# A change to a kernel

A Trainium2 kernel in raw Bass. Each change is traced through the code before it is run; then its result is given, and at the end why.

## The inputs

The reference program's inputs, by name, type and shape:

~~~text
L0_attn_x: float32 [4, 512, 512]
L0_attn_wq: float32 [512, 4096]
L0_attn_wk: float32 [512, 1024]
L0_attn_wv: float32 [512, 1024]
L0_attn_wo: float32 [4096, 512]
L0_ffn_weight: float32 [512, 512]
L0_ffn_scale_param: float32 [512]
L0_c: float32 [4, 512]
L0_wmod: float32 [512, 3072]
L1_attn_Wq: float32 [512, 512]
L1_attn_bq: float32 [512]
L1_attn_Wk: float32 [512, 512]
L1_attn_bk: float32 [512]
L1_attn_Wv: float32 [512, 512]
L1_attn_bv: float32 [512]
L1_attn_Wo: float32 [512, 512]
L1_attn_bo: float32 [512]
L1_ffn_route_w: float32 [8, 512]
L1_ffn_A: float32 [8, 16, 512]
L1_ffn_Bw: float32 [8, 512, 16]
L1_c: float32 [4, 512]
L1_wmod: float32 [512, 3072]
~~~

## The kernel

This version passes the check below. Parts that the changes do not touch are left out, as marked.

~~~python
from contextlib import ExitStack
import numpy as np
import concourse.bass as bass
from concourse import mybir
F32 = mybir.dt.float32
F32R = mybir.dt.float32r
BF16 = mybir.dt.bfloat16
I32 = mybir.dt.int32
ALU = mybir.AluOpType
ACT = mybir.ActivationFunctionType
AX = mybir.AxisListType
P = 128
B, T, D = 4, 512, 512
KT = D // P
HB = 2
NT = HB * T // P
TT = T // P
# ... lines 18 to 26 left out
LANES = 32
# ... lines 28 to 80 left out
class QkvWeights:
# ... lines 82 to 94 left out
    def his(self, act):
        act.wait_ge(self.b_came, 48)
        for i in QKV_ORDER:
            act.wait_ge(self.came[i], 16)
            for k in range(KT):
                self.nc.scalar.copy(self.wh[:, i, k], self.raw[:, i, k]).then_inc(self.hi, 1)
# ... lines 101 to 148 left out
class GroupWeights:
# ... lines 150 to 171 left out
    def split_hi(self, what, i):
        raw, hi, lo = self.parts(what, i)
        return self.nc.scalar.copy(hi, raw)
    def split_lo(self, what, i, engine=None):
# ... lines 176 to 178 left out
def stage_first(nc, held, a, half, weights):
    with Stage(nc, f"ln{half}") as st:
# ... lines 181 to 186 left out
        pT = [st.ps(f"pT{i}", [P, T]) for i in range(HB * KT)]
        stat_done, newton = st.sem("stat_done"), st.sem("newton")
        xn_done, turned, scaled = (st.sem(n) for n in ("xn_done", "turned", "scaled"))
# ... lines 190 to 195 left out
        if half == 0:
            cT, ec = st.sb("cT", [P, KT, 2 * B]), st.sb("ec", [P, KT, 2 * B])
            wm = [st.sb(f"wm{i}", [P, KT, D]) for i in range(2)]
            pM = pT[HB * KT - 2:]
            kept = [st.sb(f"kept{i}", [P, D]) for i in range(2)]
            summed = pT[HB * KT - 3][:, 0:2 * KT * B].rearrange("p (i m b) -> p i m b", i=2, b=B)
# ... lines 202 to 208 left out
        with nc.Block() as block:
# ... lines 210 to 291 left out
            def _(pe):
                def turn(b):
                    for j in range(TT):
                        pe.wait_ge(xn_done, b * TT + j + 1)
                        for k in range(KT):
                            mm = pe.transpose(pT[b * KT + k][:, j * P:(j + 1) * P], xn[:, b * TT + j, k * P:(k + 1) * P],
                                              held.ident)
                    mm.then_inc(turned, 1)
                if half == 0:
                    pe.wait_ge(ident_in, 16)
                    pe.wait_ge(silu_done, 1)
                    for i in range(2):
                        pe.wait_ge(wm_in[i], 16)
                        for k in range(KT):
                            mm = pe.matmul(pM[i][k * LANES:(k + 1) * LANES, :], held.silu[:, k, 0, :], wm[i][:, k, :], start=True, stop=True)
                        mm.then_inc(mod_full, 1)
                turn(0)
                if half == 0:
                    for i in range(2):
                        pe.wait_ge(mod_kept, i + 1)
                        for m in range(KT):
                            mm = pe.matmul(summed[:, i, m], kept[i][:, m * P:(m + 1) * P], held.pick, start=True, stop=True)
                        mm.then_inc(mod_summed, 1)
                    pe.wait_ge(mod_done, 2)
                turn(1)
            @block.scalar
            def _(act):
# ... lines 319 to 331 left out
                if half == 0:
                    for i in range(2):
                        act.wait_ge(mod_full, i + 1)
                        nc.scalar.copy(kept[i][:], pM[i][:]).then_inc(mod_kept, 1)
                for b in range(HB):
                    act.wait_ge(turned, b + 1)
                    if half == 0 and b == 0:
                        act.wait_ge(mod_done, 2)
                    for k in range(KT):
                        i = b * KT + k
                        nc.scalar.activation(hf[:, i, :], pT[i][:], ACT.Identity,
                                             bias=held.modh[:, 0, 0, k, b:b + 1],
                                             scale=held.modh[:, 0, 1, k, b:b + 1]).then_inc(scaled, 1)
                    for k in range(KT):
                        act.wait_ge(scaled, b * KT + k + 1)
                        nc.scalar.copy(hh[:, k, b * T:(b + 1) * T], hf[:, b * KT + k, :]).then_inc(act_hi, 1)
# ... lines 348 to 351 left out
NH = UNITS * R0
KEYS_AT = [None] + [R0 * (u - 1) + (u > 1) for u in range(1, UNITS)]
VALUES_AT = [None] + [R0 * (u - 1) + 2 for u in range(1, UNITS)]
STEP_KINDS = [[(kind, at.index(n)) for kind, at in (("K", KEYS_AT), ("V", VALUES_AT)) if n in at]
              + [("Q", n + 2)] * (n + 2 < NH) for n in range(NH)]
STEP_KINDS[0].reverse()
PROJ = [("K", 0), ("Q", 0), ("V", 0), ("Q", 1)] + [p for step in STEP_KINDS for p in step]
STEP_PROJ = [[PROJ.index(p) for p in step] for step in STEP_KINDS]
ROPE = [e for e, (kind, _) in enumerate(PROJ) if kind != "V"]
# ... lines 361 to 369 left out
def weight_splits():
# ... lines 371 to 373 left out
    for gr in range(GB - 1):
        n0 = 2 * R0 * gr
        used = lambda kind, i: PROJ.index((kind, i))
        at[n0 + 2].append(("kv", 0, gr + 1, used("K", 2 * gr + 1)))
# ... lines 378 to 380 left out
        for i in range(R0):
            at[n0 + 8 + i].append(("o", i, gr + 1, 4 * (4 * gr + 2 + i // 2) + 3))
    return at
SPLITS = weight_splits()
SPLIT_LIST = [s for step in SPLITS for s in step]
LATER = [(0, 2), (0, 5), (1, 2), (1, 5), (0, 3), (0, 4), (1, 0), (1, 1), (1, 3), (1, 4)]
NGATE = 4
LATER_AT = 55
STEP_OF = [0] * 4 + [n for n, step in enumerate(STEP_PROJ) for e in step]
def stage_groups(nc, held, a, wts, half):
    QS = HD ** -0.5
    with Stage(nc, f"gqa{half}") as st:
        hh, hl, x, y = held.hh, held.hl, held.x, held.y
        kh = [st.sb(f"kh{b}", [P, T], F32R) for b in range(2)]
        kl = [st.sb(f"kl{b}", [P, T], F32R) for b in range(2)]
        vt = held.gate[:, 0, :]
        vh = [st.sb(f"vh{b}", [P, T], F32R) for b in range(2)]
        vl = [st.sb(f"vl{b}", [P, T], F32R) for b in range(2)]
        qh = [st.sb(f"qh{i}", [P, T], F32R) for i in range(2)]
        ql = [st.sb(f"ql{i}", [P, T], F32R) for i in range(2)]
        rot = [x[:, TT + i, :] for i in range(2)]
        full = [x[:, TT + 2 + i, :] for i in range(2)]
        prob = [st.sb(f"prob{i}", [P, 10 * P]) for i in range(2)]
        pth, ptl = st.sb("pth", [P, 2, 10 * P], F32R), st.sb("ptl", [P, 2, 10 * P], F32R)
        oh = [st.sb(f"oh{i}", [P, 2, T], F32R) for i in range(2)]
        ol = [st.sb(f"ol{i}", [P, 2, T], F32R) for i in range(2)]
        nmax = [st.sb(f"nmax{i}", [P, TT]) for i in range(2)]
        den = [st.sb(f"den{i}", [P, TT]) for i in range(2)]
        rden = [st.sb(f"rden{i}", [P, TT]) for i in range(2)]
        pj = st.ps("pj", [P, T])
# ... lines 411 to 416 stand in the diff
        rotated, cosed = st.sem("rotated"), st.sem("cosed")
        v_out, v_turned, v_hi, v_lo = st.sem("v_out"), st.sem("v_turned"), st.sem("v_hi"), st.sem("v_lo")
        sined, roped, rope_hi, rope_lo = st.sem("sined"), st.sem("roped"), st.sem("rope_hi"), st.sem("rope_lo")
        s_full, max_done, exp_done = st.sem("s_full"), st.sem("max_done"), st.sem("exp_done")
        recip, normed = st.sem("recip"), st.sem("normed")
        pt_full, pt_hi, pt_lo = st.sem("pt_full"), st.sem("pt_hi"), st.sem("pt_lo")
        o_full, o_hi, o_lo = st.sem("o_full"), st.sem("o_hi"), st.sem("o_lo")
        w_full, w_added = st.sem("w_full"), st.sem("w_added")
        w_hi, w_lo = st.sem("w_hi"), st.sem("w_lo")
        x_back = st.sem("x_back")
        chunk_in, chunk_full, chunk_kept, chunk_summed, chunk_left = (st.sem(n) for n in (
            "chunk_in", "chunk_full", "chunk_kept", "chunk_summed", "chunk_left"))
        gate_step, gate_turned, gate_left = st.sem("gate_step"), st.sem("gate_turned"), st.sem("gate_left")
        sign_in, scale_step = st.sem("sign_in"), st.sem("scale_step")
        rows_out, gate_in = st.sem("rows_out"), st.sem("gate_in")
        later = LATER if half == 0 else []
        if later:
            gT = st.sb("gT", [P, NGATE, B, KT])
            NG = NGATE * B * KT
            gwork = st.sb("gwork", [P, 2 * NG])
            gabs, gsgn = gwork[:, 0:NG], gwork[:, NG:]
            kept = [wts.raw_kv[:, i].rearrange("p k n -> p (k n)") for i in range(2)]
            grow = gwork[0:NG, :]
            sp_scale, row_scale = st.sb("sp_scale", [P, KT]), st.sb("row_scale", [P, KT])
        bank = [pj] * len(PROJ)
        bank[1], bank[2], bank[4] = pO, pW, pW
        NTILES = NH // 2 * TT
        first_gated, first_new, first_stat, newton = (st.sem(n) for n in ("first_gated", "first_new", "first_stat", "newton"))
        stats = st.sb("stats", [P, TT, 6])
        var, half_var, step = (st.sb(n, [P, TT]) for n in ("var", "half_var", "step"))
        NEWTON = 3
        FIRST_ADDED = NTILES - 2 * TT
        def wbank(d):
            return pO if d % TT == 1 or d == NTILES - 1 else pW
        def split_no(what, i, group):
# ... lines 452 to 459 stand in the diff
            @block.sync
            def _(sp):
                wts.load_o(sp, wo_in, 0)
                if later:
                    sp.dma_start(sp_scale[:], a["scale_param"]).then_inc(sign_in, 16)
                for i in range(GB - 1):
                    if i:
                        sp.wait_ge(w_lo, last_split(("q", "kv"), i))
                    wts.load_qkv(sp, qkv_in, i + 1)
                    sp.wait_ge(w_lo, last_split(("o",), i))
                    wts.load_o(sp, wo_in, i + 1)
                sp.wait_ge(w_lo, last_split(("q", "kv"), GB - 1))
                if not later:
                    sp.wait_ge(v_turned, UNITS)
                    load_gates(sp, held, a, 0, half, gate_in)
                for j, (l, c) in enumerate(later):
                    if j == 6:
                        sp.wait_ge(w_lo, last_split(("o",), GB - 1))
                        sp.dma_start(wts.raw_o[:], a["w_sign"].rearrange("(k p) n -> p k n", p=P)).then_inc(sign_in, 16)
                    if j:
                        sp.wait_ge(chunk_full, j)
                    sp.dma_start(wts.raw_q[:], a["wmod0" if l == 0 else "wmod1"][:, c * D:(c + 1) * D].rearrange("(k p) n -> p k n", p=P)
                                 ).then_inc(chunk_in, 16)
                    if j == 7:
                        sp.wait_ge(rows_out, 16)
                        sp.wait_ge(v_turned, UNITS)
                        load_gates(sp, held, a, 0, half, gate_in)
                    if j == 6:
                        sp.wait_ge(gate_left, 1)
                        sp.dma_start(a["gates"].rearrange("g b (m p) -> (g b m) p", p=P), grow).then_inc(rows_out, 16)
# ... lines 490 to 496 left out
            def _(pe):
                def free(e):
                    kind, i = PROJ[e]
                    if kind == "V":
                        pe.wait_ge(v_out, i + 1)
                    else:
                        pe.wait_ge(cosed, ROPE.index(e) + 1)
                def project(e):
                    kind, i = PROJ[e]
# ... lines 506 to 516 left out
                    for k in range(KT):
# ... lines 518 to 523 left out
                        for wp, hp in ((wh, hh), (wh, hl), (wl, hh)):
                            mm = pe.matmul(bank[e][:], wp, hp[:, k, t], start=(n == 0), stop=(n == 3 * KT - 1))
                            n += 1
                    mm.then_inc(proj_full, 1)
                def turn_values(u):
                    pe.wait_ge(v_out, u + 1)
                    if u:
                        pe.wait_ge(pt_lo, 3 * (R0 * u - 2) + 2)
                    for j in range(TT):
                        mm = pe.transpose(pT[1][:, j * P:(j + 1) * P], vt[:, j * P:(j + 1) * P], held.ident)
                    mm.then_inc(v_turned, 1)
                def scores(n):
                    u, r = n // R0, n % 2
                    q, k = PROJ.index(("Q", n)), PROJ.index(("K", u))
                    def part(i, parts):
                        s, c = S_AT[i]
                        t, wide = slice(i * P, (i + 1) * P), max((i + 1) * P, NARROW)
                        for m in parts:
                            qp, kp = ((qh, kh), (qh, kl), (ql, kh))[m]
                            mm = pe.matmul(pS[s][:, c:c + wide], qp[r][:, t], kp[u % 2][:, 0:wide], start=(m == 0), stop=(m == 2))
                        return mm
                    def drained(s):
                        if n:
                            pe.wait_ge(max_done, 4 * (n - 1) + S_MAXES[s])
                    pe.wait_ge(rope_hi, ROPE.index(q) + 1)
                    pe.wait_ge(rope_lo, ROPE.index(k) + 1)
                    drained(0)
                    part(1, (0, 1))
                    drained(1)
                    part(0, (0, 1))
                    pe.wait_ge(rope_lo, ROPE.index(q) + 1)
                    part(1, (2,)).then_inc(s_full, 1)
                    part(0, (2,))
                    part(2, (0, 1, 2)).then_inc(s_full, 1)
                    drained(2)
                    if n >= 3:
                        pe.wait_ge(o_lo, (n - 1) // 2 * 2)
                    part(3, (0, 1, 2)).then_inc(s_full, 1)
                def turn(n, jobs):
# ... lines 563 to 570 stand in the diff
                            pe.wait_ge(v_lo, 1)
# ... lines 572 to 578 stand in the diff
                    u, m, last = 2 * p // R0, 0, 3 * len(blocks) - 1
                    for j, chunk, at, src, w in blocks:
                        pe.wait_ge(pt_lo, 3 * (2 * p + 1) + chunk + 1)
                        v = slice(j * P, (j + 1) * P)
                        for vp, pp in ((vh, pth), (vh, ptl), (vl, pth)):
                            mm = pe.matmul(out[:, :, at:at + w], vp[u % 2][:, v], pp[:, :, src:src + w], start=(m == 0), stop=(m == last))
                            m += 1
                    mm.then_inc(o_full, 1)
                def weigh_early(p):
                    if p == 0:
# ... lines 589 to 594 stand in the diff
                    pe.wait_ge(max_done, 4 * min(2 * p + 3, NH))
                    weigh(p, late, [(0, 0, 0, PT_OFF[0] + 2 * P, 2 * P), (1, 1, 0, PT_OFF[1] + P, 2 * P),
                                    (2, 2, 0, PT_OFF[2], 2 * P), (3, 2, P, PT_OFF[3], P)])
                def out_proj(d):
                    pair, i = d // TT, d % TT
                    if d == 0:
                        free(4)
# ... lines 602 to 607 stand in the diff
                    t = slice(i * P, (i + 1) * P)
                    m = 0
                    for h in (2 * pair, 2 * pair + 1):
                        for op, wp in ((oh, wts.oh), (oh, wts.ol), (ol, wts.oh)):
                            mm = pe.matmul(wbank(d)[:], op[pair % 2][:, h % 2, t], wp[:, h % R0, :], start=(m == 0), stop=(m == 5))
                            m += 1
                    mm.then_inc(w_full, 1)
                def modulate(j):
                    n = LATER_AT + j
                    if j < len(later):
                        free(max(e for e in range(len(PROJ)) if bank[e] is pj and STEP_OF[e] <= n))
                        if j:
                            pe.wait_ge(chunk_kept, j)
                        pe.wait_ge(chunk_in, 16 * (j + 1))
                        for k in range(KT):
                            mm = pe.matmul(pj[k * LANES:(k + 1) * LANES, :], held.silu[:, k, later[j][0], :], wts.raw_q[:, k, :],
                                           start=True, stop=True)
                        mm.then_inc(chunk_full, 1)
                    if j:
                        pe.wait_ge(chunk_kept, j)
                        pe.wait_ge(pt_lo, 3 * min(n, NH - 1) + 3)
                        if j > 1:
                            pe.wait_ge(chunk_left, j - 1)
                        if j == NGATE + 1:
                            pe.wait_ge(gate_step, 5)
                            pe.transpose(pT[0][0:NGATE * B * KT, T - P:], gT[:].rearrange("p g b m -> p (g b m)"), held.ident).then_inc(gate_turned, 1)
                        for m in range(KT):
                            mm = pe.matmul(pT[0][:, m * B:(m + 1) * B], kept[(j - 1) % 2][:, m * P:(m + 1) * P], held.pick, start=True, stop=True)
                        mm.then_inc(chunk_summed, 1)
                for e in range(4):
                    project(e)
                turn_values(0)
                scores(0)
                for n in range(NH):
                    if n == 0:
# ... lines 643 to 659 stand in the diff
                    if n % 2 == 0:
                        if p:
                            out_proj(TT * (p - 1))
                            out_proj(TT * (p - 1) + 1)
                        if later and n >= LATER_AT:
                            modulate(n - LATER_AT)
                        if p:
                            out_proj(TT * (p - 1) + 2)
                    else:
                        weigh_early(p)
                        if p:
                            out_proj(TT * (p - 1) + 3)
                        weigh_late(p)
                        if later and n >= LATER_AT:
                            modulate(n - LATER_AT)
                for d in range(NTILES - TT, NTILES):
                    if later and d % 2:
                        modulate(len(later) - (NTILES - 1 - d) // 2)
                    out_proj(d)
            @block.scalar
            def _(act):
                def leave(e):
                    kind, i = PROJ[e]
                    act.wait_ge(proj_full, e + 1)
                    if kind == "V":
                        if i:
                            act.wait_ge(v_turned, i)
                        nc.scalar.copy(vt[:], bank[e][:]).then_inc(v_out, 1)
                        return
                    r = ROPE.index(e)
                    if r >= 2:
                        act.wait_ge(rope_lo, r - 1)
                    scale = QS if kind == "Q" else 1.0
                    nc.scalar.mul(rot[r % 2][0:64, :], bank[e][64:128, :], scale).then_inc(rotated, 1)
                    nc.scalar.mul(rot[r % 2][64:128, :], bank[e][0:64, :], scale).then_inc(rotated, 1)
                def value_his(u):
                    act.wait_ge(v_turned, u + 1)
                    if u >= 2:
                        act.wait_ge(o_full, R0 * (u - 1))
                    nc.scalar.copy(vh[u % 2][:], pT[1][:]).then_inc(v_hi, 1)
                def exps(n):
                    r = n % 2
                    for s, tiles in enumerate(S_OF):
                        act.wait_ge(max_done, 4 * n + S_MAXES[s])
                        if n >= 2 and s == 0:
                            act.wait_ge(recip, n - 1)
                        for i in tiles:
                            p = prob[r][:, P_OFF[i]:P_OFF[i] + (i + 1) * P]
                            ins = nc.scalar.activation(p, p, ACT.Exp, scale=-1.0,
                                                       bias=nmax[r][:, i:i + 1], accum_out=den[r][:, i:i + 1])
                        ins.then_inc(exp_done, 1)
                def pt_his(n, ks):
                    for k in ks:
                        act.wait_ge(pt_full, 3 * n + k + 1)
# ... lines 714 to 720 stand in the diff
                        act.wait_ge(w_full, TT * (p - 1))
                    nc.scalar.copy(oh[p % 2][:, :, part * HALF_T:(part + 1) * HALF_T], (early, late)[part]).then_inc(o_hi, 1)
                def keep(j):
                    act.wait_ge(chunk_full, j + 1)
                    if j >= 2:
                        act.wait_ge(chunk_summed, j - 1)
                    nc.scalar.copy(kept[j % 2], pj[:]).then_inc(chunk_kept, 1)
                def weight_his(n):
                    for what, i, group, user in SPLITS[n]:
                        if what != "o":
                            act.wait_ge(qkv_in, 32 * group)
                            act.wait_ge(proj_full, user + 1)
                        else:
                            act.wait_ge(wo_in, 16 * (group + 1))
                            if user is not None:
                                act.wait_ge(w_full, user + 1)
                        wts.split_hi(what, i).then_inc(w_hi, 1)
                for e in range(4):
                    leave(e)
                value_his(0)
                exps(0)
                for n in range(NH):
# ... lines 743 to 749 stand in the diff
                        exps(n + 1)
                    if n == NH - 2:
# ... lines 752 to 763 stand in the diff
                        if 0 <= n - LATER_AT < len(later):
                            keep(n - LATER_AT)
                        weight_his(n)
                    else:
                        output_hi(n // 2, 0)
                        weight_his(n)
                        output_hi(n // 2, 1)
                        if 0 <= n - LATER_AT < len(later):
                            keep(n - LATER_AT)
                for j in range(NH - LATER_AT, len(later)):
                    keep(j)
            @block.vector
            def _(dve):
                def leave(e):
                    kind, i = PROJ[e]
                    if kind == "V":
                        return
                    r = ROPE.index(e)
                    dve.wait_ge(rotated, 2 * r + 2)
                    scale = QS if kind == "Q" else 1.0
                    nc.vector.scalar_tensor_tensor(full[r % 2][:], bank[e][:], scale, held.cosT, ALU.mult,
                                                   ALU.mult).then_inc(cosed, 1)
                def value_los(u):
                    dve.wait_ge(v_hi, u + 1)
                    nc.vector.tensor_tensor(vl[u % 2][:], pT[1][:], vh[u % 2][:].bitcast(F32), ALU.subtract).then_inc(v_lo, 1)
                def rope_parts(e):
                    kind, i = PROJ[e]
                    if kind == "V":
                        return
                    r = ROPE.index(e)
                    dve.wait_ge(roped, r + 1)
                    if kind == "Q" and i >= 2:
                        dve.wait_ge(s_full, 3 * (i - 1))
                    if kind == "K" and i >= 2:
                        dve.wait_ge(s_full, 3 * R0 * (i - 1))
                    dst = kh[i % 2] if kind == "K" else qh[i % 2]
                    nc.vector.tensor_copy(dst[:], full[r % 2][:]).then_inc(rope_hi, 1)
                def maxes(n):
                    r = n % 2
                    if n >= 2:
                        dve.wait_ge(exp_done, 3 * (n - 1))
                        dve.wait_ge(pt_full, 3 * (n - 1))
                    for s, tiles in enumerate(S_OF):
                        dve.wait_ge(s_full, 3 * n + s + 1)
                        for i in tiles:
                            w, c = (i + 1) * P, S_AT[i][1]
                            nc.vector.tensor_tensor_reduce(prob[r][:, P_OFF[i]:P_OFF[i] + w], pS[s][:, c:c + w],
                                                           held.mask[:, T - w:T], -1.0, LARGEST, ALU.add, ALU.min,
                                                           nmax[r][:, i:i + 1]).then_inc(max_done, 1)
                def pt_los(n, ks):
# ... lines 814 to 820 stand in the diff
                    t = slice(part * HALF_T, (part + 1) * HALF_T)
                    nc.vector.tensor_tensor(ol[p % 2][:, :, t], (early, late)[part], oh[p % 2][:, :, t].bitcast(F32),
                                            ALU.subtract).then_inc(o_lo, 1)
                def norms(n):
                    dve.wait_ge(exp_done, 3 * n + 3)
                    nc.vector.reciprocal(rden[n % 2][:], den[n % 2][:]).then_inc(recip, 1)
                    dve.wait_ge(recip, n + 1)
                    for i in range(TT):
                        p = prob[n % 2][:, P_OFF[i]:P_OFF[i] + (i + 1) * P]
                        ins = nc.vector.tensor_scalar(p, p, rden[n % 2][:, i:i + 1], None, ALU.mult)
                    ins.then_inc(normed, 1)
                def add(d):
                    dve.wait_ge(w_full, d + 1)
                    if d >= TT:
                        dve.wait_ge(w_added, d - TT + 1)
                    j = (d // (2 * TT)) % HB * TT + d % TT
                    nc.vector.tensor_tensor(y[:, j, :], wbank(d)[:], y[:, j, :], ALU.add).then_inc(w_added, 1)
                links = [0]
                def link(ins):
                    links[0] += 1
                    ins.then_inc(newton, 1)
                    dve.wait_ge(newton, links[0])
                def first_residual(j):
                    dve.wait_ge(first_gated, j + 1)
                    nc.vector.tensor_tensor(held.x[:, j, :], held.x[:, j, :], y[:, j, :], ALU.add).then_inc(first_new, 1)
                    dve.wait_ge(first_new, j + 1)
                    nc.vector.bn_stats(stats[:, j, :], held.x[:, j, :]).then_inc(first_stat, 1)
                def first_norm():
                    for j in range(TT):
                        dve.wait_ge(first_stat, j + 1)
# ... lines 851 to 862 left out
                def modulation(j):
                    l, c = later[j]
                    dve.wait_ge(chunk_summed, j + 1)
                    got = pT[0][:, 0:KT * B].rearrange("p (m b) -> p m b", b=B)
                    if j == NGATE:
                        dve.wait_ge(gate_turned, 1)
                        nc.vector.tensor_copy(grow, pT[0][0:NGATE * B * KT, T - P:]).then_inc(gate_left, 1)
                    if j < NGATE:
                        nc.vector.tensor_copy(gT[:, j].rearrange("p b m -> p m b"), got).then_inc(chunk_left, 1)
                    else:
                        ci = (0, 1, 3, 4).index(c)
                        nc.vector.tensor_scalar(held.modT[:, l, ci], got, float(ci % 2), None, ALU.add).then_inc(chunk_left, 1)
                    if j == NGATE - 1:
                        g = gT[:].rearrange("p g b m -> p (g b m)")
                        dve.wait_ge(chunk_left, NGATE)
                        nc.vector.scalar_tensor_tensor(gabs, g, -1.0, g, ALU.mult, ALU.max).then_inc(gate_step, 1)
                        nc.vector.tensor_scalar(gsgn, g, 0.0, 2.0, ALU.is_ge, ALU.mult).then_inc(gate_step, 1)
                        dve.wait_ge(gate_step, 2)
                        nc.vector.tensor_scalar_max(gabs, gabs, 0.25).then_inc(gate_step, 1)
                        nc.vector.tensor_scalar_add(gsgn, gsgn, -1.0).then_inc(gate_step, 1)
                        dve.wait_ge(gate_step, 4)
                        nc.vector.tensor_tensor(g, gabs, gsgn, ALU.mult).then_inc(gate_step, 1)
                def sign_scale():
                    dve.wait_ge(sign_in, 32)
                    nc.vector.tensor_reduce(row_scale[:], wts.raw_o[:], AX.X, ALU.add, apply_absolute_value=True).then_inc(scale_step, 1)
                    dve.wait_ge(scale_step, 1)
                    nc.vector.tensor_scalar(row_scale[:], row_scale[:], 1.0 / D, 1e-8, ALU.mult, ALU.max).then_inc(scale_step, 1)
                    dve.wait_ge(scale_step, 2)
                    nc.vector.tensor_tensor(row_scale[:], row_scale[:], sp_scale[:], ALU.mult).then_inc(scale_step, 1)
                leave(0)
                leave(1)
                rope_parts(0)
                rope_parts(1)
                leave(3)
                value_los(0)
                rope_parts(3)
                maxes(0)
                norms(0)
                for n in range(NH):
# ... lines 902 to 908 stand in the diff
                        maxes(n + 1)
                    for e in step_e(n, 1):
                        rope_parts(e)
                    if n == 0:
                        rope_parts(STEP_PROJ[0][0])
                    if n + 1 < NH:
# ... lines 915 to 926 stand in the diff
                        value_los(n // R0 + 1)
                    p = n // 2
                    if n % 2:
                        output_lo(p, 0)
                    if p:
                        add(TT * (p - 1) + 3 * (n % 2))
                    for e in step_e(n, 0) if n else STEP_PROJ[0][1:]:
                        rope_parts(e)
                    if n % 2:
                        output_lo(p, 1)
                    elif p:
                        add(TT * (p - 1) + 1)
                    if later and n > LATER_AT:
                        modulation(n - LATER_AT - 1)
                        if n == NH - 2:
                            sign_scale()
                    if n % 2 == 0 and p:
                        add(TT * (p - 1) + 2)
                    if n == NH - 2:
                        first_residual(0)
                        first_residual(1)
                first_norm()
                for d in range(NTILES - TT, NTILES):
                    if later and d % 2:
                        modulation(len(later) - 1 - (NTILES - 1 - d) // 2)
                    add(d)
            @block.gpsimd
            def _(pool):
                def rope(e):
                    kind, i = PROJ[e]
# ... lines 957 to 962 left out
                    pool.wait_ge(cosed, r + 1)
                    nc.gpsimd.tensor_tensor(full[r % 2][:], full[r % 2][:], rot[r % 2][:], ALU.add).then_inc(roped, 1)
                def rope_lo_part(e):
                    kind, i = PROJ[e]
# ... lines 967 to 970 left out
                    hi, lo = (kh[i % 2], kl[i % 2]) if kind == "K" else (qh[i % 2], ql[i % 2])
# ... lines 972 to 988 left out
                pool.wait_ge(w_added, FIRST_ADDED)
# ... lines 990 to 992 left out
def stage_middle(nc, held, a, hf, signs, qkv, gates, later, kd0, half):
    with Stage(nc, f"mid{half}") as st:
# ... lines 995 to 1002 left out
        pT = [st.ps(f"pT{k}", [P, T]) for k in range(KT)]
# ... lines 1004 to 1006 left out
        xn_done, turned, scaled, h_hi, h_lo = (st.sem(n) for n in ("xn_done", "turned", "scaled", "h_hi", "h_lo"))
# ... lines 1008 to 1035 left out
        def item_bank(n):
            return pT[n % KT] if n < NI or n // KT == NI // KT + 1 else pF[n % KT]
        with nc.Block() as block:
# ... lines 1039 to 1065 left out
            def _(pool):
# ... lines 1067 to 1093 left out
                pool.wait_ge(turned, 2 * HB)
# ... lines 1095 to 1187 left out
            def _(pe):
                def turn(i):
                    b = batch(i)
                    into = pT
                    if i == LAST:
                        into = pF
                        pe.wait_ge(z_done, NT)
                    elif i:
                        pe.wait_ge(scaled, i * KT)
                    for j in range(TT):
                        if i == LAST:
                            pe.wait_ge(last_xn, j + 1)
                        else:
                            pe.wait_ge(xn_done, i * TT + j + 1)
                        for k in range(KT):
                            mm = pe.transpose(into[k][:, j * P:(j + 1) * P], y[:, b * TT + j, k * P:(k + 1) * P], held.ident)
                    mm.then_inc(turned, 1)
                def signed(j):
# ... lines 1206 to 1209 left out
                    for k in range(KT):
                        mm = pe.matmul(pF[j % 4][:], hf[j // TT][:, k, j % TT * P:(j % TT + 1) * P], sgn[:, k, :],
                                       start=(k == 0), stop=(k == KT - 1))
                    mm.then_inc(full, 1)
                def project(n):
# ... lines 1215 to 1219 left out
                    elif n >= NI + 4:
                        pe.wait_ge(left, n - 7)
                    c = slice(m * P, (m + 1) * P)
                    for k in range(KT):
# ... lines 1224 to 1227 left out
                        for i, (wp, hp) in enumerate(((wh, hh), (wh, hl), (wl, hh))):
                            mm = pe.matmul(item_bank(n)[:], wp[:, w, k, c], hp[:, k, b * T:(b + 1) * T],
                                           start=(k == 0 and i == 0), stop=(k == KT - 1 and i == 2))
                    mm.then_inc(p_full, 1)
                turn(0)
                signed(0)
                signed(1)
                turn(1)
                for j in range(2, NT):
                    signed(j)
                turn(2)
                for n in range(N):
                    if n == TURN:
                        turn(3)
                    project(n)
            @block.scalar
            def _(act):
                def features(i):
# ... lines 1246 to 1252 left out
                    act.wait_ge(turned, i + 1)
# ... lines 1254 to 1256 left out
                    for k in range(KT):
# ... lines 1258 to 1260 left out
                        nc.scalar.activation(hf[b if i < HB else 0][:, k], (pF if i == LAST else pT)[k][:], ACT.Identity, **by).then_inc(scaled, 1)
                        if i == HB:
                            nc.scalar.activation(hh[:, k, t], pT[k][:], ACT.Identity, **by).then_inc(h_hi, 1)
# ... lines 1264 to 1290 left out
VW = D1 + 1
UB = 4
LU = LO // UB
LC = 4
# ... lines 1295 to 1301 left out
def stage_heads_and_finish(nc, held, a, kd0, out, ws, gates, half):
    with Stage(nc, f"tail{half}") as st:
        NR, NS, NO, NK, NV = 4, 2, 3, 4, 3
# ... lines 1305 to 1325 left out
        pOf = [st.ps(f"pO{i}", [P, D]) for i in range(NO)]
        pO = [p[:, 0:LC * 4 * VW].rearrange("p (l r x) -> p l r x", l=LC, r=4) for p in pOf]
# ... lines 1328 to 1334 left out
        s_full, copied, top_done, shifted, exp_done, masked, turned = (st.sem(n) for n in (
            "s_full", "copied", "top_done", "shifted", "exp_done", "masked", "turned"))
# ... lines 1337 to 1356 left out
        def wait_bank(pe, kind, j):
            n = users.index((kind, j)) - 8
            if n < 0:
                if n >= NS - 8 + len(pG):
                    pe.wait_ge(o_left, CHUNKS)
                elif n >= len(pG) - 8:
# ... lines 1363 to 1396 left out
        with nc.Block() as block:
# ... lines 1398 to 1427 left out
            def _(pe):
                def scores(c):
# ... lines 1430 to 1434 left out
                    for l in range(LC):
                        for r in range(4):
                            mm = pe.matmul(pS[c % NS][32 * r:32 * r + 32, 4 * l:4 * l + 4, :],
                                           qq[u % NK // 2][rows(u), l0 + l, r * H1:(r + 1) * H1],
                                           kd[u % NK // 2][rows(u), :, 4 * (l0 + l) + r, :], start=True, stop=True)
                    mm.then_inc(s_full, 1)
                def weigh(c):
# ... lines 1442 to 1444 left out
                    pe.wait_ge(turned, c + 1)
                    if c >= NO:
                        pe.wait_ge(o_left, c - NO + 1)
                    for l in range(LC):
                        for j in range(4):
                            mm = pe.matmul(pO[c % NO][32 * j:32 * j + 32, l], pt[c % NR][:, 4 * l + j, :],
                                           bd[u % NV][:, :, :, s0 + 4 * l + j], start=True, stop=True)
                    mm.then_inc(pv_full, 1)
                def project(j):
                    pe.wait_ge(at_in[j // TT][j % TT], 64)
                    wait_bank(pe, "o", j)
                    for k in range(KT):
                        mm = pe.matmul(bank("o", j)[:], at[:, k, j * P:(j + 1) * P], out.w[:, k, :],
                                       start=(k == 0), stop=(k == KT - 1))
                    mm.then_inc(p_full, 1)
                def turn(j):
                    pe.wait_ge(xn_done, j + 1)
                    wait_bank(pe, "t", j)
                    for k in range(KT):
                        mm = pe.transpose(bank("t", j)[:, k * P:(k + 1) * P], xn[:, j % TT, k * P:(k + 1) * P], held.ident)
                    mm.then_inc(x_turned, 1)
                def down(j):
                    pe.wait_ge(scaled, KT * (j + 1))
                    wait_bank(pe, "a", j)
                    for k in range(KT):
                        mm = pe.matmul(bank("a", j)[:, 0:NA], hf[:, j % TT, k], ws.wA[:, k, :],
                                       start=(k == 0), stop=(k == KT - 1))
                    mm.then_inc(a_full, 1)
                def turn_weights(g):
                    pe.wait_ge(routed, g + 1)
                    wait_bank(pe, "w", g)
                    for j in groups[g]:
                        mm = pe.transpose(bank("w", g)[:, j % TT * P:(j % TT + 1) * P], wt[:, j % TT, :], held.ident)
                    mm.then_inc(w_turned, 1)
# ... lines 1479 to 1489 left out
                turn(0)
                turn(1)
                turn(2)
                down(0)
                turn(3)
# ... lines 1495 to 1498 left out
                turn(4)
                turn(5)
# ... lines 1501 to 1507 left out
                turn(6)
                turn(7)
# ... lines 1510 to 1517 left out
            def _(act):
# ... lines 1519 to 1529 left out
                def lowered(j):
# ... lines 1531 to 1533 left out
                    nc.scalar.copy(hs[:, j % TT, :], bank("a", j)[:, 0:NA]).then_inc(a_left, 1)
                def weights_left(g):
# ... lines 1536 to 1539 left out
                    nc.scalar.copy(wtT[:, c], bank("w", g)[:, c]).then_inc(w_left, 1)
                load_scores(act, 1)
                zeros = held.mask[:, 0:P].rearrange("p (o x) -> p o x", o=1).to_broadcast([P, 4 * LU, P])
                nc.scalar.copy(kd[1][:].rearrange("p j (s r) g -> p (j s) (r g)", r=4), zeros).then_inc(k_zeroed, 1)
                for c in range(CHUNKS + 1):
                    if c < CHUNKS:
# ... lines 1546 to 1548 left out
                        nc.scalar.copy(sc[c % NR][:], pS[c % NS][:]).then_inc(copied, 1)
# ... lines 1550 to 1574 left out
            def _(dve):
# ... lines 1576 to 1594 left out
                def transpose(c):
                    dve.wait_ge(masked, c + 1)
                    if c >= NR:
                        dve.wait_ge(pv_full, c - NR + 1)
                    nc.vector.transpose(pt[c % NR][:].rearrange("p t h -> p (t h)"),
                                        prob[c % NR][:].rearrange("p t h -> p (t h)")).then_inc(turned, 1)
                def output(c):
                    b, l0 = c // HALF, c % HALF * LC
                    dve.wait_ge(pv_full, c + 1)
                    nc.vector.reciprocal(rden[c % 2][:], pO[c % NO][:, :, :, D1:]).then_inc(recip, 1)
                    dve.wait_ge(recip, c + 1)
                    nc.vector.tensor_tensor(o[b][:, :, :, l0:l0 + LC].rearrange("p x j l -> p l j x"), pO[c % NO][:, :, :, 0:D1],
# ... lines 1607 to 1690 left out
            def _(pool):
# ... lines 1692 to 1697 left out
                for c in range(CHUNKS):
                    pool.wait_ge(top_done, c + 1)
                    if c >= NR:
                        pool.wait_ge(turned, c - NR + 1)
# ... lines 1702 to 1706 left out
def build(nc, a):
    with ExitStack() as ctx:
# ... lines 1709 to 1725 left out
        for half in range(B // HB):
# ... lines 1727 to 1734 left out
            with ExitStack() as octx:
# ... lines 1736 to 1738 left out
                with ExitStack() as qctx:
                    features(qctx, f"second{half}")
                    qkv = QkvWeights(qctx, nc, a, half)
                    with ExitStack() as sctx:
                        hf = [sctx.enter_context(nc.sbuf_tensor(f"mid{half}_hf{b}", [P, KT, T], F32)) for b in range(HB)]
# ... lines 1744 to 1778 left out
~~~

## The check

Each version is built for the chip and then run in the instruction-level simulator with its race detector on. The run must end, and the outputs must be finite and agree with the reference within bounds. A version can fail by a data race, a semaphore race, a deadlock, NaN or inf, wrong values, a read of memory that it has not written, or a refusal by the build. The simulator fills memory that was never written with NaN and refuses most reads of bytes that still belong to an earlier tile.

## Change 1, to the kernel above

~~~diff
--- before.py
+++ after.py
@@ -411,6 +411,7 @@
         pS = [st.ps(f"pS{i}", [P, T]) for i in range(3)]
         pT = [st.ps(f"pT{i}", [P, T]) for i in range(2)]
         pO, pW = st.ps("pO", [P, T]), st.ps("pW", [P, D])
+        turned = (pT[0], pT[1], pO)
         early, late = (p[:].rearrange("p (h t) -> p h t", h=2) for p in (pO, pS[2]))
         qkv_in, wo_in = st.sem("qkv_in"), st.sem("wo_in")
         proj_full = st.sem("proj_full")
@@ -452,8 +453,6 @@
             return next(n for n, s in enumerate(SPLIT_LIST) if s[:3] == (what, i, group)) + 1
         def last_split(kinds, group):
             return max(n for n, s in enumerate(SPLIT_LIST) if s[0] in kinds and s[2] == group) + 1
-        def key_step(n):
-            return any(PROJ[e][0] == "K" for e in step_e(n, 1))
         def step_e(n, slot):
             return [e for e in STEP_PROJ[n] if n and (PROJ[e][0] == "Q") == (slot == 0)]
         with nc.Block() as block:
@@ -563,8 +562,14 @@
                     for k, js in jobs:
                         if k == 0 and later and n > LATER_AT + 1:
                             pe.wait_ge(chunk_left, n - LATER_AT - 1)
-                        if 3 * n + k >= 2:
-                            pe.wait_ge(pt_lo, (3 * n, 3 * n - 1, 3 * n + 1)[k])
+                        if k < 2 and n:
+                            pe.wait_ge(pt_lo, 3 * n - 2 + k)
+                        elif k == 2 and n < 2:
+                            pe.wait_ge(cosed, 2)
+                        elif k == 2 and n % 2:
+                            pe.wait_ge(w_added, TT * (n // 2 - 1) + 2)
+                        elif k == 2:
+                            pe.wait_ge(o_lo, n - 1)
                         if k == 1 and n % R0 == R0 - 1 and n + 1 < NH:
                             pe.wait_ge(v_lo, n // R0 + 2)
                         if k == 1 and n == 0:
@@ -572,7 +577,7 @@
                         for j in js:
                             for i in range(j, TT):
                                 c = PT_OFF[j] - PT_CHUNK[k][0] + (i - j) * P
-                                mm = pe.transpose(pT[k % 2][:, c:c + P],
+                                mm = pe.transpose(turned[k][:, c:c + P],
                                                   prob[n % 2][:, P_OFF[i] + j * P:P_OFF[i] + (j + 1) * P], held.ident)
                         mm.then_inc(pt_full, 1)
                 def weigh(p, out, blocks):
@@ -589,6 +594,7 @@
                         pe.wait_ge(cosed, 2)
                     else:
                         pe.wait_ge(w_added, TT * (p - 1) + 2)
+                    pe.wait_ge(pt_lo, 3 * (2 * p + 2))
                     pe.wait_ge(v_lo, 2 * p // R0 + 1)
                     weigh(p, early, [(0, 0, 0, PT_OFF[0], 2 * P), (1, 1, P, PT_OFF[1], P)])
                 def weigh_late(p):
@@ -602,6 +608,8 @@
                     if i == 0:
                         pe.wait_ge(o_lo, 2 * pair + 2)
                         pe.wait_ge(w_lo, split_no("o", (2 * pair + 1) % R0, pair // (R0 * HB // 2)))
+                    if i == 1 and d < NTILES - TT:
+                        pe.wait_ge(pt_lo, 3 * (2 * pair + 3))
                     before = [f for f in range(max(0, d - TT), d) if wbank(f) is wbank(d)]
                     if before:
                         pe.wait_ge(w_added, before[-1] + 1)
@@ -643,17 +651,13 @@
                         for e in STEP_PROJ[0]:
                             project(e)
                     pe.wait_ge(normed, n + 1)
-                    turn(n, ((0, (0,)), (1, (1,))))
+                    turn(n, ((0, (0,)), (1, (1,)), (2, (2, 3))))
                     for e in step_e(n, 1):
                         project(e)
                     if n + 1 < NH:
                         scores(n + 1)
-                    if key_step(n):
-                        turn(n, ((2, (2, 3)),))
                     for e in step_e(n, 0):
                         project(e)
-                    if not key_step(n):
-                        turn(n, ((2, (2, 3)),))
                     if n % R0 == 2 and n // R0 + 1 < UNITS:
                         turn_values(n // R0 + 1)
                     p = n // 2
@@ -714,7 +718,7 @@
                         if n >= 2:
                             act.wait_ge(o_full, n // 2 * 2)
                         c, w = PT_CHUNK[k]
-                        nc.scalar.copy(pth[:, n % 2, c:c + w], pT[k % 2][:, 0:w]).then_inc(pt_hi, 1)
+                        nc.scalar.copy(pth[:, n % 2, c:c + w], turned[k][:, 0:w]).then_inc(pt_hi, 1)
                 def output_hi(p, part):
                     act.wait_ge(o_full, 2 * p + part + 1)
                     if p >= 2:
@@ -743,7 +747,7 @@
                     if n == 0:
                         for e in STEP_PROJ[0]:
                             leave(e)
-                    pt_his(n, (0, 1))
+                    pt_his(n, (0, 1, 2))
                     for e in step_e(n, 1):
                         leave(e)
                     if n + 1 < NH:
@@ -752,12 +756,8 @@
                         act.wait_ge(rope_lo, len(ROPE))
                         act.dma_start(x[:, TT:2 * TT, :], a["x"][(half * HB + 1) * T:(half * HB + 2) * T, :].rearrange("(j p) d -> p j d", p=P)
                                       ).then_inc(x_back, 16)
-                    if key_step(n):
-                        pt_his(n, (2,))
                     for e in step_e(n, 0):
                         leave(e)
-                    if not key_step(n):
-                        pt_his(n, (2,))
                     if n % R0 == 2 and n // R0 + 1 < UNITS:
                         value_his(n // R0 + 1)
                     if n % 2 == 0:
@@ -814,7 +814,7 @@
                     for k in ks:
                         dve.wait_ge(pt_hi, 3 * n + k + 1)
                         c, w = PT_CHUNK[k]
-                        nc.vector.tensor_tensor(ptl[:, n % 2, c:c + w], pT[k % 2][:, 0:w], pth[:, n % 2, c:c + w].bitcast(F32),
+                        nc.vector.tensor_tensor(ptl[:, n % 2, c:c + w], turned[k][:, 0:w], pth[:, n % 2, c:c + w].bitcast(F32),
                                                 ALU.subtract).then_inc(pt_lo, 1)
                 def output_lo(p, part):
                     dve.wait_ge(o_hi, 2 * p + part + 1)
@@ -902,7 +902,7 @@
                     if n == 0:
                         for e in STEP_PROJ[0]:
                             leave(e)
-                    pt_los(n, (0, 1))
+                    pt_los(n, (0, 1, 2))
                     for e in step_e(n, 1):
                         leave(e)
                     if n + 1 < NH:
@@ -915,12 +915,8 @@
                         norms(n + 1)
                     if n == NH - 1:
                         first_residual(2)
-                    if key_step(n):
-                        pt_los(n, (2,))
                     for e in step_e(n, 0):
                         leave(e)
-                    if not key_step(n):
-                        pt_los(n, (2,))
                     if n == NH - 1:
                         first_residual(3)
                     if n % R0 == 2 and n // R0 + 1 < UNITS:
~~~

### Trace

1. The hunks in order.
- `turned = (pT[0], pT[1], pO)` names a bank for each chunk.
- `key_step` is deleted.
- In `turn`, the waits for k = 0, 1, 2 are rewritten, and chunk 2 is written to pO instead of pT[0].
- `weigh_early` gains `pt_lo >= 3*(2*p+2)`.
- `out_proj` gains a `pt_lo` wait for i = 1 outside the last pair.
- PE, scalar and vector each handle chunk 2 directly after chunks 0 and 1, before the K/V work and `scores(n + 1)`.
- `pt_his` and `pt_los` read `turned[k]`.

2. Names and space. `pO` is bound one line above `turned`. The semaphores printed in this stage include `v_turned` and `gate_turned`, but no plain `turned`. Every printed call of `key_step` is removed. Some gpsimd lines are left out, and they cannot be judged. No allocation is added: pj, pS0-2, pT0-1, pO and pW remain, eight banks. Chunk 2 holds j = 2 (two blocks) and j = 3 (one block), so it is 3*128 = 384 fp32, or 1536 bytes, inside a 2 KiB bank. ScalarE and VectorE may read PSUM, and the vector subtract still has one PSUM input (`turned[k]`) and one SBUF input (`pth`).

3. Waits for chunks 0 and 1. `pt_lo` rises three times per step, in order k = 0, 1, 2. pT[0] now holds only chunk 0 of step n-1, which is drained at count 3(n-1)+1 = 3n-2, and the wait is `3 * n - 2 + k` with k = 0. For k = 1 it is 3n-1, the drain of chunk 1. At n = 1 these are 1 and 2. Each lo subtract waits for its `pt_hi`, so the scalar read is covered too. Both counts are exact.

4. pO at n = 0. Its earlier content is projection 1, Q0 (`bank[1] = pO`). ROPE index 1 gives `cosed` 2, and the vector multiply waits `rotated` 4, after both scalar reads. `pe.wait_ge(cosed, 2)` therefore closes this reuse.

5. pO at n = 1. The only k = 2 wait is again `cosed >= 2`, yet pO was written by chunk 2 of step 0. Can the new transpose hit it undrained? `pe.wait_ge(normed, n + 1)` requires normed 2 before `turn(1)`. That comes from `norms(1)` on vector, issued in step 0 after `pt_los(0, (0, 1, 2))`. The Trainium skill's VectorE and PSUM pages describe a strict FIFO queue, with the next op held back until the pipe empties, but warn that this does not make a read-after-write visible. A later instruction can also start early when not held. Issue order alone, with no wait, is thus weak; here PE waits for `normed`, whose increment stands on a vector instruction after the subtract, and the path between them can be followed.

6. Following that path: after the chunk 2 subtract, vector runs four `maxes(1)` reductions. `exps(1)` on scalar waits for `max_done` 8 at the last, `norms(1)` waits `exp_done` 6, then the reciprocal, then `recip` 2, then four multiplies, the last carrying `normed`. The subtract is a predecessor in one FIFO of the instructions whose semaphores form this chain. The code already needs that kind of completion order: `ins.then_inc(normed, 1)` stands only on the last of four multiplies, and `pt_lo` as a cumulative counter needs subtracts to finish in order. The scalar read of chunk 2 precedes the subtract through `pt_hi` 3. The reuse is ordered by `normed`, though not by `pt_lo` 3.

7. pO at n = 2. Step 1 ends with `weigh_early(0)` in pO. Turn chunk 2 waits `o_lo >= n - 1` = 1, which is `output_lo(0, 0)`, the early half; it in turn follows `o_hi` 1. Generally, n = 2p needs early of pair p-1, count 2(p-1)+1 = n-1. Exact.

8. `out_proj` in pO. At n = 2, d = 1 waits `pt_lo >= 3*(0+3)` = 9, which is all of step 2's chunks, and i = 0 has waited `o_lo` 2. At n = 3, turn chunk 2 waits `w_added >= TT*(1-1)+2` = 2, so add(1) has read pO. At n = 20 (p = 10), d = 37 has pair 9 and waits 3*21 = 63 = 3(n+1). At n = 21, the wait is 4*9+2 = 38, the add of d = 37. At n = NH-1 the same formula names the i = 1 tile of pair NH/2-2.

9. `weigh_early`. At n = 1 it waits `pt_lo` 6; at n = 3, 12; at n = 2p+1, 3(n+1). That is chunk 2 of the same step, the last user of pO. Its first matmul has `start=(m == 0)`. The Trainium skill's PSUM page says such a matmul clears the written bits over the bank and the quadrants, so bits left by the transposes cannot turn the first writes of later columns into sums.

10. Tail. For d = NTILES-3 (i = 1, last pair) the new wait is skipped. Is chunk 2 of NH-1 drained? `weigh_early` of the last pair waited 3*NH, and i = 0 waited `o_lo` NH, so pO is free. d = NTILES-1 uses pO and waits `w_added` for d = NTILES-3 through `before`.

11. Cycles. At an even step, PE waits in turn for `o_lo` n-1. Vector issues that in step n-1, and scalar its `output_hi` in step n-1; both depend on weighs that PE issued in step n-1. At an odd step, `w_added` comes from `add(TT*(p-1)+1)` in vector's previous step, whose matmul PE already issued. The new `pt_lo` 3(n+1) is met by vector's first work in step n, fed by scalar's first work, fed by `turn(n)`. Step 0 asks only for `cosed` 2. All three engines moved chunk 2 to the same place relative to leaves, scores and maxes. No cycle forms.

12. Operands. `pt_his` still waits `o_full >= n // 2 * 2`: at n = 2 and 3 this is 2, both weighs of pair 0, issued in step 1. So moving chunk 2 earlier does not overwrite `pth` under a reader; `ptl` follows via `pt_hi`. `weigh` still waits `pt_lo` 3(2p+1)+chunk+1, with chunk 2 giving 6 for pair 0. `maxes(n)` waits `pt_full` 3(n-1), still all of turn n-2.

13. Shared pT banks. `turn_values(u)` waits 3(R0*u-2)+2, chunk 1 of the step it stands in, unchanged, and the later k = 1 wait on `v_lo` stays. `modulate` waits `pt_lo` 3*min(n, NH-1)+3, stronger than pT[0] now needs, and the next chunk 0 waits `chunk_left`. Both close. Removing chunk 2 from pT[0] takes away a user there.

14. Weighing. pO's users alternate as turn, projection of i = 1, turn, early weigh, and each transition has an exact wait. The riskiest new access is chunk 2 of n = 1 into pO, where `cosed` 2 is stale and `pe.wait_ge(normed, n + 1)` is what orders it. Residual risk lies there and in the gpsimd lines left out. The forecast is that the version passes.

Verdict before the run: it passes the check (chance of passing: 87 in 100).

### Result

The version passed the check. It also gave the right result on a Trainium2 chip.

## Why change 1 passed

A near version failed with a data race:

~~~text
PsumBankConflict: PSUM bank conflict (core 0): PE WRITE(gqa0_pO) and the earlier Activation READ(gqa0_pO) both use PSUM bank 6, partitions 0-31, and nothing orders them: the earlier instruction is Activation instruction #56 and engine PE is only synchronized with Activation instructions through #54.
Prior Instruction I-5979 : ACT TensorCopy wait:S[gqa0_pt_full]>=6 out=[dt.float32r@gqa0_pth_set+2176:[[2560, 128], [1, 384]]] in=[dt.float32@gqa0_pO_set:[[512, 128], [1, 384]]]  update:S[gqa0_pt_hi]++1
[cut]
~~~

From that version to this one:

~~~diff
--- before.py
+++ after.py
@@ -595,4 +595,5 @@
                     else:
                         pe.wait_ge(w_added, TT * (p - 1) + 2)
+                    pe.wait_ge(pt_lo, 3 * (2 * p + 2))
                     pe.wait_ge(v_lo, 2 * p // R0 + 1)
                     weigh(p, early, [(0, 0, 0, PT_OFF[0], 2 * P), (1, 1, P, PT_OFF[1], P)])
@@ -608,4 +609,6 @@
                         pe.wait_ge(o_lo, 2 * pair + 2)
                         pe.wait_ge(w_lo, split_no("o", (2 * pair + 1) % R0, pair // (R0 * HB // 2)))
+                    if i == 1 and d < NTILES - TT:
+                        pe.wait_ge(pt_lo, 3 * (2 * pair + 3))
                     before = [f for f in range(max(0, d - TT), d) if wbank(f) is wbank(d)]
                     if before:
~~~

Chunk 2 now shares pO with the early weighing and the i = 1 output projection, so pO changes user within each step. The riskiest point is the odd step. `turn(1)` writes chunk 2 to pO, and `weigh_early(0)` then starts matmuls into the same bank. Its first block waits only for `pt_lo` 3*1+0+1 = 4, chunk 0. The added `pe.wait_ge(pt_lo, 3 * (2 * p + 2))` asks for 6, which follows both the scalar copy and the vector subtract of chunk 2.

The near version lacks that line. Its message shows a scalar copy from pO that waits for `gqa0_pt_full` 6, which is chunk 2 of step 1, unordered with a PE write. PE was synchronized only through Activation #54, and the read is #56, which fits a wait that covers chunk 0 alone. The message does not name the PE write, but in PE's program order the next write to pO after `turn(1)` is `weigh_early(0)`.

At even steps `pe.wait_ge(pt_lo, 3 * (2 * pair + 3))` does the same for `out_proj`: at n = 2 it asks for 9. A version without only that line is not run.

The return to chunk 2 is held by `o_lo` n-1 or `w_added`, and at n = 1 by `normed` 2. The rule comes from the message and the Trainium skill's PSUM page: two engines' accesses to one bank and quadrant must be ordered, whatever the columns.

The trace in hindsight. Steps 8 and 9 decided it: they recount the waits 9 at n = 2 and 6 at n = 1 that drain chunk 2 before the next pO write.

Step 11 is false in "Step 0 asks only for `cosed` 2": `turn(0)` also waits `v_lo` 1 at k = 1, and `normed` 1 stands before it. Both come from work ahead of the loop, so no cycle follows.

Step 14 ranks the step 0 to step 1 reuse as riskiest. The pass settles, for the checker, that this reuse is accepted; the near run shows the fault that the new wait prevents was at the next transition, chunk 2 to the early weigh. The doubt about left-out gpsimd lines rested on unseen code and is settled for this build by the pass.

To carry over. When a transposed chunk is moved into a PSUM bank that other matmuls use, check each next writer of that bank for a wait on the chunk's last drain, since the writer's own operand wait may cover only an earlier chunk.
